# Two FiLM-conditioned attention layers over four batches, both masked

A Trainium2 kernel in raw Bass, and a series of changes to it. Each change is traced through the code, then its result is given.

Five engine streams run in one block: DMAs on sync, small statistics and splits on GpSimd, activations on the scalar engine, reductions and normalisation on the vector engine, and matmuls and transposes on the tensor engine. In layer 1 each `turn(pre, att_b, post)` runs 16 steps that overlap the projections of one batch, the attention of the batch before it and the output stage of the batch before that. Layer 1 gives the eight PSUM banks fixed roles in those turns: `SCORES` from bank 0, `MAXIMA` from 3, then `OUTPUT`, `TURNED` and `SIDE`. Every cross-engine order is an explicit semaphore wait, and a counted signal asks for `b * self.per_batch + k`. The last batch leaves the turns through `last_post`, which uses the separate `tail` semaphores.

## The inputs

The reference program's inputs, by name, type and shape:

~~~text
x: float32 [4, 512, 256]
cond_2048: float32 [4, 512]
mask_BxSx1_fk1: float32 [4, 512, 1]
mask_BxS_ff1: float32 [4, 512]
L0_cond_ln_w: float32 [256]
L0_cond_ln_b: float32 [256]
L0_cond_Wq: float32 [256, 256]
L0_cond_bq: float32 [256]
L0_cond_Wk: float32 [256, 256]
L0_cond_bk: float32 [256]
L0_cond_Wv: float32 [256, 256]
L0_cond_bv: float32 [256]
L0_cond_W_emb: float32 [512, 512]
L0_cond_b_emb: float32 [512]
L0_cond_ln2_w: float32 [256]
L0_cond_ln2_b: float32 [256]
L0_cond_W_out: float32 [256, 256]
L0_cond_b_out: float32 [256]
L1_cond_norm_w: float32 [256]
L1_cond_norm_b: float32 [256]
L1_cond_q_w: float32 [256, 256]
L1_cond_q_b: float32 [256]
L1_cond_k_w: float32 [256, 256]
L1_cond_k_b: float32 [256]
L1_cond_v_w: float32 [256, 256]
L1_cond_v_b: float32 [256]
L1_cond_emb_w: float32 [512, 512]
L1_cond_emb_b: float32 [512]
L1_cond_sb_norm_w: float32 [256]
L1_cond_sb_norm_b: float32 [256]
L1_cond_out_w: float32 [256, 256]
L1_cond_out_b: float32 [256]
~~~

## The kernel

This version passes the check below. Parts that the changes do not touch are left out, as marked.

~~~python
from contextlib import ExitStack
import numpy as np
import concourse.bass as bass
from concourse import mybir
P = 128
B, T, D, TE = 4, 512, 256, 512
NT = T // P
KT = D // P
H0, DH0 = 8, 32
H1, DH1 = 16, 16
G, HG = 4, 4
EPS = 1e-5
MASKED = 1.0e6
N_COLS = 46
SPLIT = 6 * DH1
R_MASK = SPLIT
R_MAX = R_MASK + 3
K_MAX = R_MAX
K_EXP = R_MAX + 2
PROBS = 2
PLACES_Q = (slice(0, 3), slice(3, 5), slice(5, 6))
PLACES_K = (slice(1, 6, 2), slice(2, 5, 2), slice(0, 1))
F32 = mybir.dt.float32
BF16 = mybir.dt.bfloat16
ALU = mybir.AluOpType
ACT = mybir.ActivationFunctionType
AX = mybir.AxisListType
# ... lines 28 to 30 left out
    def at(self, b, k):
        return b * self.per_batch + k
# ... lines 33 to 39 left out
def build(nc, a, out):
    with ExitStack() as ctx:
        def sb(name, shape, dt=F32):
            return ctx.enter_context(nc.sbuf_tensor(name, shape, dt))
        def sem(name):
            return ctx.enter_context(nc.semaphore(name))
        def counted(name, per_batch):
            return Signal(sem(name), per_batch)
# ... lines 48 to 80 left out
        film = by_batch[:, 0:8, :].rearrange("p (i c f) b -> p i c f b", i=2, c=2)
        minus_half = sb("minus_half", [P, NT])
        eps_col = sb("eps_col", [P, NT])
        x = sb("x", [P, B, NT, D])
        xn = [sb("xn_in", [P, NT, D]), sb("xn_mid", [P, NT, D])]
        xn_t = [sb(f"xn_t{i}", [P, KT, T]) for i in range(2)]
        stats = [sb(f"stats{i}", [P, NT, 6]) for i in range(2)]
        mean_var = [sb(f"mean_var{i}", [P, NT, 2]) for i in range(2)]
        var_eps = [sb(f"var_eps{i}", [P, NT]) for i in range(2)]
        rstd = [sb(f"rstd{i}", [P, NT]) for i in range(2)]
        spare = sb("spare", [P, 8])
        film_now = sb("film_now", [P, 2 * KT])
        mask_now = sb("mask_now", [P, NT])
        half_h = sb("half_h", [P, KT, T])
        tanh_h = sb("tanh_h", [P, KT, T])
        y = sb("y", [P, NT, D])
        mask1_part = sb("mask1_part", [B, 3, T], BF16)
        qk = sb("qk", [P, KT, 2, T])
        qk_rest = sb("qk_rest", [P, KT, 2, T])
        qk_part = sb("qk_part", [P, 3, KT, 2, T], BF16)
# ... lines 101 to 107 left out
        k_stack = sb("k_stack", [P, H1, T], BF16)
        v_sum = sb("v_sum", [P, NT, D])
        v1 = sb("v1", [P, NT, H1, 32])
        row_max = sb("row_max", [P, G, NT, HG])
        max_rest = sb("max_rest", [P, G, NT, HG])
        max_part = sb("max_part", [P, G, NT, 2, HG], BF16)
        max_row = sb("max_row", [2 * HG, G, T], BF16)
        o_sb = sb("o_sb", [P, 2, T])
        o_rec = sb("o_rec", [P, G, NT, HG])
        probs_room = probs[:, :, :, :].rearrange("p a b t -> p (a b t)")
        in_probs = lambda at, n: probs_room[:, at * T:(at + n) * T]
        qv = in_probs(0, 4).rearrange("p (n d) -> p n d", d=2 * D)
        k_exp = in_probs(4, KT).rearrange("p (f t) -> p f t", t=T)
        q_exp = in_probs(6, 2).rearrange("p (n d) -> p n d", d=D)
        q_t = sb("q_t", [P, KT, T])
        k_tok = sb("k_tok", [P, NT, D])
        mask0_wide = sb("mask0_wide", [P, T])
        att = sb("att", [P, KT, P])
        k_negmax = sb("k_negmax", [P, KT])
# ... lines 127 to 131 left out
        ps = ctx.enter_context(nc.psum_tensor("ps", [P, 8, 512], F32))
        scratch = nc.dram_tensor("scratch", (KT, 2, SPLIT, P // DH1, T), BF16, kind="Internal").ap()
        mask1_scratch = nc.dram_tensor("mask1_scratch", (B, 3, T), BF16, kind="Internal").ap()
        SCORES = 0
        MAXIMA = 3
        OUTPUT = 5
        TURNED = 6
        SIDE = 7
        loads = ("cols", "ident", "x_first", "w_k0_qv0", "vectors", "masks", "w_qkv1", "w_emb", "w_out", "x_rest")
        loaded = {name: sem(f"loaded_{name}") for name in loads}
        s_tanh_c, s_cond_t, s_wide, s_ident_bf = sem("s_tanh_c"), sem("s_cond_t"), sem("s_wide"), sem("s_ident_bf")
        s_bias0_ps, s_weights0, s_bias1_ps, s_setup = sem("s_bias0_ps"), sem("s_weights0"), sem("s_bias1_ps"), sem("s_setup")
        s_setup_pool, s_setup_dve = sem("s_setup_pool"), sem("s_setup_dve")
        s_v1_clear, s_bias1_read = sem("s_v1_clear"), sem("s_bias1_read")
        s_last = sem("s_last")
        s_part_ps, s_part = sem("s_part_ps"), sem("s_part")
        s_mask_parts, s_mask_kept = sem("s_mask_parts"), sem("s_mask_kept")
        stats_ready = [counted(f"stats_ready{i}", 1) for i in range(4)]
        rstd_ready = [counted(f"rstd_ready{i}", 1) for i in range(4)]
        xn_ready = [counted(f"xn_ready{i}", NT) for i in range(4)]
        tp_ready = [counted(f"tp_ready{i}", KT) for i in range(4)]
        xnt_ready = [counted(f"xnt_ready{i}", KT) for i in range(2)]
        half_ready = [counted(f"half_ready{i}", KT) for i in range(2)]
# ... lines 155 to 198 left out
        y1_done = counted("y1_done", G)
        stored = counted("stored", 16)
        dve_a = counted("dve_a", 7)
        dve_b = counted("dve_b", 5)
        dve_pre = counted("dve_pre", 1)
        dve_att = counted("dve_att", 2 * G)
        norm_y = counted("norm_y", G)
        dve_post = counted("dve_post", 2)
        mask_now_ready = counted("mask_now_ready", 1)
        pool_norm = [counted(f"pool_norm{i}", 1) for i in range(4)]
        SETUP_POOL = 4
        STEPS = G * NT
        tail = {name: sem(f"tail_{name}") for name in ("sum", "stats", "var", "rstd", "xn", "tp", "half", "tanh", "silu", "out", "x")}
        half_of = lambda j: slice(j * T // 2, (j + 1) * T // 2)
        OUT_BANKS = (4, SIDE)
        XN_POST, OUT_AT = (5, 6), (9, 10)
        PRE_AT = {1: ("xn", 0), 2: ("xn", 1), 3: ("qk", 0), 4: ("qk", 1), 7: ("qk", 2), 8: ("qk", 3), 11: ("v", 0), 12: ("v", 1)}
        SECOND_PART = {6: 0, 10: 1}
        FIRST_PRE_AT = {1: ("qk", 2), 2: ("qk", 3), 3: ("v", 0), 4: ("v", 1)}
        FIRST_SECOND_PART = {4: 1}
        FIRST_MAXIMA = 4
        block = ctx.enter_context(nc.Block())
        rows = lambda v: v.rearrange("(c p) n -> p c n", p=P)
        tokens_of = lambda b: x[:, bass.ds(b, 1), :, :].rearrange("p a n d -> p (a n) d")
        def first(b):
            return isinstance(b, int) and b == 0
        TURN_AT, ATT_AT, Y_AT, NORM_AT, XN_AT, SILU_AT, LAST_AT = 0, 1, 2, 3, 4, 5, 6
        EARLY_BANK = 5
# ... lines 227 to 256 left out
        def _(sp):
# ... lines 258 to 310 left out
            def turn(pre, att_b, post, beside=lambda s: None):
                if att_b is not None:
                    if not first(att_b):
                        sp.wait_ge(s_ps.sem, s_ps.at(att_b - 1, STEPS * HG))
                    load_stack(att_b, 3)
                    load_max(att_b, 1)
                if pre is not None:
                    keep(pre, 0, 0)
                if att_b is not None:
                    load_max(att_b, 2)
                if pre is not None:
                    keep(pre, 0, 1)
                    keep(pre, 0, 2)
                    if att_b is None:
                        sp.wait_ge(s_mask_kept, 16)
                        sp.wait_ge(s_setup_pool, SETUP_POOL)
                    else:
                        sp.wait_ge(s_ps.sem, s_ps.at(att_b, NT * HG))
                    load_stack(pre, 0)
                    keep(pre, 1, 0)
                    if att_b is not None:
                        sp.wait_ge(s_ps.sem, s_ps.at(att_b, 2 * NT * HG))
                    load_stack(pre, 1)
                if att_b is not None:
                    load_max(att_b, 3)
                if pre is not None:
                    keep(pre, 1, 1)
                    keep(pre, 1, 2)
                if post is not None:
                    sp.wait_ge(x_ready[1].sem, x_ready[1].at(post, 2))
                    sp.dma_start(out[post].rearrange("(n p) d -> p n d", p=P), tokens_of(post)).then_inc(stored.sem, 16)
                if pre is not None:
                    if att_b is not None:
                        sp.wait_ge(s_ps.sem, s_ps.at(att_b, 3 * NT * HG))
                    load_stack(pre, 2)
                    load_max(pre, 0)
# ... lines 347 to 353 left out
            sp.wait_ge(s_last, 2 * 16)
        @block.gpsimd
        def _(pool):
            k0 = [0]
            def link(instruction):
                k0[0] += 1
                instruction.then_inc(s_setup_pool, 1)
                pool.wait_ge(s_setup_pool, k0[0])
            link(nc.gpsimd.memset(minus_half[:, :], -0.5))
            link(nc.gpsimd.memset(eps_col[:, :], EPS))
            def clear():
                link(nc.gpsimd.memset(q_stack[SPLIT:P, :, :], 1.0))
                link(nc.gpsimd.memset(k_stack[SPLIT:P, :, :], 1.0))
                assert k0[0] == SETUP_POOL
                pool.wait_ge(loaded["masks"], 2 * 16)
                link(nc.gpsimd.tensor_scalar(mask1_rest[:, 0, :], mask1_rows, 1.0, MASKED, ALU.subtract, ALU.mult))
                link(nc.gpsimd.tensor_copy(mask1_part[:, 0, :], mask1_rest[:, 0, :]))
                link(nc.gpsimd.tensor_tensor(mask1_rest[:, 1, :], mask1_rest[:, 0, :], mask1_part[:, 0, :], ALU.subtract))
                link(nc.gpsimd.tensor_copy(mask1_part[:, 1, :], mask1_rest[:, 1, :]))
                link(nc.gpsimd.tensor_tensor(mask1_rest[:, 2, :], mask1_rest[:, 1, :], mask1_part[:, 1, :], ALU.subtract))
                nc.gpsimd.tensor_copy(mask1_part[:, 2, :], mask1_rest[:, 2, :]).then_inc(s_mask_parts, 1)
            def norm(i, b):
                m = i % 2
                pool.wait_ge(stats_ready[i].sem, stats_ready[i].at(b, 1))
                nc.gpsimd.tensor_tensor(var_eps[m][:, :], mean_var[m][:, :, 1], eps_col[:, :], ALU.add).then_inc(pool_norm[i].sem, 1)
                pool.wait_ge(pool_norm[i].sem, pool_norm[i].at(b, 1))
                nc.gpsimd.tensor_tensor(rstd[m][:, :], var_eps[m][:, :], minus_half[:, :], ALU.pow).then_inc(rstd_ready[i].sem, 1)
            def plus_bias(layer, b):
                pool.wait_ge(xn_ready[2 * layer].sem, xn_ready[2 * layer].at(b, NT))
                nc.gpsimd.tensor_tensor(spare[:, 4:5], eps_col[:, 0:1], eps_col[:, 0:1], ALU.add)
                nc.gpsimd.tensor_tensor(tokens_of(b), tokens_of(b), bias_out[:, layer:layer + 1, :].to_broadcast([P, NT, D]),
                                        ALU.add).then_inc(plus_ready[layer].sem, 1)
            def split(b, f):
                pool.wait_ge(part0_ready.sem, part0_ready.at(b, f + 1))
                nc.gpsimd.tensor_tensor(qk_rest[:, f, :, :], qk[:, f, :, :], qk_part[:, 0, f, :, :], ALU.subtract
                                        ).then_inc(rest_ready.sem, 1)
                pool.wait_ge(part1_ready.sem, part1_ready.at(b, f + 1))
                nc.gpsimd.tensor_tensor(qk_part[:, 2, f, :, :], qk_rest[:, f, :, :], qk_part[:, 1, f, :, :], ALU.subtract
                                        ).then_inc(part2_ready.sem, 1)
            def stage_a(b):
                norm(0, b)
                pool.wait_ge(loaded["vectors"], 16)
                plus_bias(0, b)
                pool.wait_ge(plus_ready[0].sem, plus_ready[0].at(b, 1))
                clear()
                pool.wait_ge(loaded["x_rest"], 16)
            def both(b, early=False):
                norm(0, b + 1)
# ... lines 402 to 411 left out
            def turn(pre, att_b, post, beside=lambda s: None):
                if pre is not None and not first(pre):
                    norm(2, pre)
                for s in range(STEPS):
                    beside(s)
                if post is not None:
                    norm(3, post)
                if pre is not None:
                    if not first(pre):
                        split(pre, 0)
                    plus_bias(1, pre)
                    split(pre, 1)
            def last_post():
                for j in range(2):
                    two = slice(2 * j, 2 * j + 2)
                    pool.wait_ge(tail["stats"], j + 1)
                    nc.gpsimd.tensor_tensor(var_eps[1][:, two], mean_var[1][:, two, 1], eps_col[:, two], ALU.add).then_inc(tail["var"], 1)
                    pool.wait_ge(tail["var"], j + 1)
                    nc.gpsimd.tensor_tensor(rstd[1][:, two], var_eps[1][:, two], minus_half[:, two], ALU.pow).then_inc(tail["rstd"], 1)
                    pool.wait_ge(tail["rstd"], j + 1)
            layer1(pool, turn, last_b, last_post)
        @block.scalar
        def _(act):
            act.wait_ge(loaded["cols"], 16)
            nc.scalar.activation(cond_tanh[:, :, :], cond, ACT.Tanh, scale=0.5).then_inc(s_tanh_c, 1)
            def take_xn_t(layer, b, f, bank):
                act.wait_ge(tp_ready[2 * layer].sem, tp_ready[2 * layer].at(b, f + 1))
                nc.scalar.copy(xn_t[layer][:, f, :], ps[:, bank, :]).then_inc(xnt_ready[layer].sem, 1)
            def modulate(layer, b, f, bank):
                act.wait_ge(tp_ready[2 * layer + 1].sem, tp_ready[2 * layer + 1].at(b, f + 1))
                nc.scalar.activation(half_h[:, f, :], ps[:, bank, :], ACT.Identity, bias=film_now[:, KT + f:KT + f + 1],
                                     scale=film_now[:, f:f + 1]).then_inc(half_ready[layer].sem, 1)
            def tanh(layer, b):
                act.wait_ge(half_ready[layer].sem, half_ready[layer].at(b, KT))
                nc.scalar.activation(tanh_h[:, :, :], half_h[:, :, :], ACT.Tanh).then_inc(tanh_ready[layer].sem, 1)
            def take_qk(b, f, side, bank):
                act.wait_ge(qk_ps.sem, qk_ps.at(b, 2 * f + side + 1))
                nc.scalar.activation(qk[:, f, side, :], ps[:, bank, :], ACT.Identity, bias=bias_col[:, 1 + side, f:f + 1]
# ... lines 450 to 463 left out
            def a_half(b, j):
# ... lines 465 to 469 left out
                nc.scalar.activation(q_exp[:, 2 * j:2 * j + 2, :], qv[:, 2 * j:2 * j + 2, 0:D], ACT.Exp
                                     ).then_inc(q_exp_ready.sem, 1)
            def b_take(b, bank, q_bank):
                act.wait_ge(k_tok_ps.sem, k_tok_ps.at(b, 1))
                nc.scalar.copy(k_tok[:, :, :], ps[:, bank:bank + 2, :]).then_inc(k_tok_ready.sem, 1)
                act.wait_ge(q_t_ps.sem, q_t_ps.at(b, 1))
                nc.scalar.copy(q_t[:, :, :], ps[:, q_bank:q_bank + 2, :]).then_inc(q_t_ready.sem, 1)
# ... lines 477 to 511 left out
            def last_b(s):
                if s == TURN_AT:
                    b_take(B - 1, 0, 2)
                if s == XN_AT:
                    modulated(B - 1, (0, 1))
            def exponential(b, s, hh):
                u = HG * s + hh
                act.wait_ge(s_ps.sem, s_ps.at(b, u + 1))
# ... lines 520 to 531 left out
            def mask_v(b, n):
# ... lines 533 to 537 left out
                nc.scalar.activation(v1[:, n, :, 0:DH1], v_sum[:, n, :].rearrange("p (h l) -> p h l", l=DH1), ACT.Copy,
                                     scale=mask_now[:, n:n + 1]).then_inc(v1_ready.sem, 1)
            def take_o(b, g):
                act.wait_ge(probs_used.sem, probs_used.at(b, NT * (g + 1)))
                if g >= 2:
                    act.wait_ge(o_tp_ps.sem, o_tp_ps.at(b, g - 1))
                elif not first(b):
                    act.wait_ge(o_tp_ps.sem, o_tp_ps.at(b - 1, G + g - 1))
                nc.scalar.copy(o_sb[:, g % 2, :], ps[:, OUTPUT, :]).then_inc(o_copied.sem, 1)
            def read_side(pre, post, s):
                if post is not None and s in XN_POST:
# ... lines 549 to 551 left out
                if pre is not None:
# ... lines 553 to 555 left out
                    if what == "qk":
                        take_qk(pre, k // 2, k % 2, SIDE)
                        if k % 2 == 1:
                            first_part(pre, k // 2)
                    seconds = FIRST_SECOND_PART if first(pre) else SECOND_PART
                    if s in seconds:
                        second_part(pre, seconds[s])
            def turn(pre, att_b, post, beside=lambda s: None):
                for s in range(STEPS):
                    beside(s)
                    for hh in range(HG):
                        if att_b is not None:
                            exponential(att_b, s, hh)
                        if hh == 0:
                            read_side(pre, post, s - 1)
                        if hh == 2 and att_b is not None and s in (4, 8, 12):
                            take_o(att_b, s // NT - 1)
                        if hh == 2 and post is not None and s == 0:
                            take_o(post, G - 1)
                        row_b, row_g = rows_turned_at(pre, att_b, s)
                        if hh == 2 and row_b is not None:
                            take_max_row(row_b, row_g)
                        if hh == 2 and pre is not None and s >= STEPS - 2:
                            mask_v(pre, s - (STEPS - 2))
                        if hh == 3 and att_b is not None and s <= 1:
                            mask_v(att_b, 2 + s)
            def last_post():
                take_o(B - 1, G - 1)
                for j in range(2):
                    for f in range(KT):
                        act.wait_ge(tail["tp"], KT * j + f + 1)
                        nc.scalar.activation(half_h[:, f, half_of(j)], ps[:, KT * j + f, 0:T // 2], ACT.Identity,
                                             bias=film_now[:, KT + f:KT + f + 1], scale=film_now[:, f:f + 1]
                                             ).then_inc(tail["half"], 1)
                    act.wait_ge(tail["half"], KT * (j + 1))
                    nc.scalar.activation(tanh_h[:, :, half_of(j)], half_h[:, :, half_of(j)], ACT.Tanh).then_inc(tail["tanh"], 1)
            layer1(act, turn, last_b, last_post)
        @block.vector
        def _(dve):
            k0 = [0]
            def link(instruction):
                k0[0] += 1
                instruction.then_inc(s_setup_dve, 1)
                dve.wait_ge(s_setup_dve, k0[0])
            def weights0():
                dve.wait_ge(loaded["cols"], 16)
                nc.vector.tensor_copy(ln_b_wide[:, :, :, :], ln_b[:, :, :].unsqueeze(3).to_broadcast([P, 2, KT, P])
                                      ).then_inc(s_wide, 1)
                dve.wait_ge(s_tanh_c, 1)
                link(nc.vector.memset(cond_t[:, :, :], 0.0))
                now = cond_t[:, :, 0:B]
                link(nc.vector.scalar_tensor_tensor(now, cond_tanh[:, :, :], 1.0, cond, ALU.add, ALU.mult))
                nc.vector.tensor_scalar(now, now, 0.5, None, ALU.mult).then_inc(s_cond_t, 1)
            def gains(layer, weights):
                for f in range(KT):
# ... lines 611 to 643 left out
            def mean_and_variance(i, b):
                m = i % 2
                nc.vector.tensor_copy(spare[:, i:i + 1], stats[m][:, 0, 0:1])
                for n in range(NT):
                    last = nc.vector.bn_aggr(mean_var[m][:, n, :], stats[m][:, n, :])
                last.then_inc(stats_ready[i].sem, 1)
            def norm_stats(i, b, src, step):
# ... lines 651 to 653 left out
                mean_and_variance(i, b)
            def norm_tile(i, b, src, n):
                m = i % 2
                if n == 0:
                    dve.wait_ge(stats_ready[i].sem, stats_ready[i].at(b, 1))
                    dve.wait_ge(rstd_ready[i].sem, rstd_ready[i].at(b, 1))
                nc.vector.tensor_scalar(xn[m][:, n, :], src[:, n, :], mean_var[m][:, n, 0:1], rstd[m][:, n:n + 1],
                                        ALU.subtract, ALU.mult).then_inc(xn_ready[i].sem, 1)
            def norm_apply(i, b, src):
                for n in range(NT):
                    norm_tile(i, b, src, n)
            def silu(layer, b, f):
                if f == 0:
                    dve.wait_ge(tanh_ready[layer].sem, tanh_ready[layer].at(b, 1))
                nc.vector.scalar_tensor_tensor(tanh_h[:, f, :], tanh_h[:, f, :], 1.0, half_h[:, f, :],
                                               ALU.add, ALU.mult).then_inc(silu_ready[layer].sem, 1)
            def residual(layer, b, j, bank):
                if j == 0:
                    dve.wait_ge(plus_ready[layer].sem, plus_ready[layer].at(b, 1))
                dve.wait_ge(out_ps[layer].sem, out_ps[layer].at(b, j + 1))
                tiles = x[:, bass.ds(b, 1), 2 * j:2 * j + 2, :].rearrange("p a n d -> p (a n) d")
                nc.vector.tensor_tensor(tiles, ps[:, bank, :].rearrange("p (n d) -> p n d", d=D), tiles,
                                        ALU.add).then_inc(x_ready[layer].sem, 1)
            def this_batch(dst, first, count, b):
                return nc.vector.tensor_copy(dst, by_batch[:, first:first + count, bass.ds(b, 1)].rearrange("p a b -> p (a b)"))
            class A:
# ... lines 680 to 707 left out
            class Bst:
                def __init__(self, b, bank, wide):
                    self.b, self.step, self.bank, self.wide = b, Chain(dve, dve_b, b), bank, wide
                def attention(self):
# ... lines 712 to 730 left out
                def silu(self):
                    for f in range(KT):
                        silu(0, self.b, f)
# ... lines 734 to 794 left out
            def maximum(b, g, m, n):
                i = (g * HG + m) * NT + n
                dve.wait_ge(a_ps.sem, a_ps.at(b, i + 1))
                nc.vector.tensor_reduce(row_max[:, g, n, m:m + 1], ps[:, MAXIMA + i % 2, :], AX.X, ALU.max
                                        ).then_inc(a_read.sem, 1)
# ... lines 800 to 807 left out
            def normalise(b, g):
                step = Chain(dve, norm_y, b)
                step.k = g
                dve.wait_ge(o_tp_ps.sem, o_tp_ps.at(b, g + 1))
                o = ps[:, TURNED, :].rearrange("p (n h c) -> p n h c", n=NT, h=HG)
                step(nc.vector.reciprocal(o_rec[:, g, :, :], o[:, :, :, DH1]))
                nc.vector.tensor_tensor(
                    y[:, :, g * HG * DH1:(g + 1) * HG * DH1].rearrange("p n (h l) -> p n h l", l=DH1),
                    o[:, :, :, 0:DH1], o_rec[:, g, :, :].unsqueeze(3).to_broadcast([P, NT, HG, DH1]), ALU.mult
                ).then_inc(y1_done.sem, 1)
# ... lines 818 to 824 left out
            def read_side(pre, post, s):
                if post is not None and s in OUT_AT:
                    residual(1, post, OUT_AT.index(s), SIDE)
                if pre is not None and piece(pre, s)[0] == "v":
                    take_v(pre, piece(pre, s)[1])
            def between(pre, att_b, post, s, n):
# ... lines 831 to 842 left out
                if post is not None:
                    if s == 1 and n == 3:
                        normalise(post, G - 1)
                    if s == 3:
                        if n == 0:
                            dve.wait_ge(y1_done.sem, y1_done.at(post, G))
                        last = token_stats(3, y, n)
                        if n == NT - 1:
                            step = Chain(dve, dve_post, post)
                            step(last)
                            mean_and_variance(3, post)
                            step(this_batch(film_now[:, :], 2 * KT, 2 * KT, post))
                    if s == 4:
                        norm_tile(3, post, y, n)
                    if s == OUT_AT[0] - 1 and n in (1, 3):
                        silu(1, post, n // 2)
                if att_b is not None:
                    if s in (5, 9, 13) and n == 1:
                        normalise(att_b, s // NT - 1)
            def turn(pre, att_b, post, beside=lambda s: None):
                for s in range(STEPS):
                    beside(s)
                    b, g, m = maxima_at(pre, att_b, s)
                    for n in range(NT):
                        if b is not None:
                            maximum(b, g, m, n)
                        between(pre, att_b, post, s, n)
                    if b is not None and m == HG - 1:
                        split_max(b, g)
            def last_post():
# ... lines 873 to 884 left out
                for j in range(2):
                    dve.wait_ge(tail["stats"], j + 1)
                    dve.wait_ge(tail["rstd"], j + 1)
                    for n in (2 * j, 2 * j + 1):
                        nc.vector.tensor_scalar(xn[1][:, n, :], y[:, n, :], mean_var[1][:, n, 0:1], rstd[1][:, n:n + 1],
                                                ALU.subtract, ALU.mult).then_inc(tail["xn"], 1)
                for j in range(2):
                    dve.wait_ge(tail["tanh"], j + 1)
                    nc.vector.scalar_tensor_tensor(tanh_h[:, :, half_of(j)], tanh_h[:, :, half_of(j)], 1.0,
                                                   half_h[:, :, half_of(j)], ALU.add, ALU.mult).then_inc(tail["silu"], 1)
                dve.wait_ge(plus_ready[1].sem, plus_ready[1].at(b, 1))
                for j in range(2):
                    dve.wait_ge(tail["out"], j + 1)
                    tiles = x[:, b, 2 * j:2 * j + 2, :]
                    nc.vector.tensor_tensor(tiles, ps[:, OUT_BANKS[j], :].rearrange("p (n d) -> p n d", d=D), tiles,
                                            ALU.add).then_inc(tail["x"], 1)
            layer1(dve, turn, last_b, last_post)
        @block.tensor
        def _(pe):
            mm = nc.tensor.matmul
            def bias_column(to, wt, layer):
                for o in range(KT):
                    for f in range(KT):
                        last = mm(to[:, o:o + 1], wt[:, f, o * P:(o + 1) * P], ln_b[:, layer, f:f + 1],
                                  start=(f == 0), stop=(f == KT - 1))
                return last
            def bias_row(to, wt, layer):
                for f in range(KT):
                    last = mm(to, ln_b_wide[:, layer, f, :], wt[:, f, :], start=(f == 0), stop=(f == KT - 1))
                return last
            def rest_of_setup():
                pe.wait_ge(qv_read.sem, 1)
# ... lines 917 to 929 left out
                for i in range(2):
                    pe.wait_ge(s_part, i + 1)
                    for o in range(4):
                        q = (i * 4 + o) * B
                        mm(ps[:, 4, q:q + B], cond_part[:, i, o * P:(o + 1) * P], sum_batches, start=True, stop=True)
                pe.wait_ge(s_part, 3)
                for o in range(KT):
                    last = mm(ps[:, 4, 32 + o:32 + 2 * KT:KT], bias_part[:, o * P:(o + 1) * P], sum_sides, start=True, stop=True)
                last.then_inc(s_bias1_ps, 1)
                pe.wait_ge(loaded["w_out"], 2 * 16)
                pe.wait_ge(s_bias1_read, 1)
            pe.wait_ge(loaded["cols"], 16)
            pe.wait_ge(s_wide, 1)
            pe.wait_ge(loaded["w_k0_qv0"], 3 * 16)
            bias_column(ps[:, 4, 0:KT], w_k0, 0)
            bias_row(ps[:, 5, :], w_qv0, 0).then_inc(s_bias0_ps, 1)
            pe.wait_ge(loaded["ident"], 16)
            def turn_xn(i, b, f, bank):
                for n in range(NT):
                    if f == 0:
                        pe.wait_ge(xn_ready[i].sem, xn_ready[i].at(b, n + 1))
                    last = nc.tensor.transpose(ps[:, bank, n * P:(n + 1) * P], xn[i % 2][:, n, f * P:(f + 1) * P], ident)
                last.then_inc(tp_ready[i].sem, 1)
            def turn_half(i, b, f, bank, half):
                for n in (2 * half, 2 * half + 1):
                    if f == 0:
                        pe.wait_ge(xn_ready[i].sem, xn_ready[i].at(b, n + 1))
                    last = nc.tensor.transpose(ps[:, bank, n * P:(n + 1) * P], xn[i % 2][:, n, f * P:(f + 1) * P], ident)
                if half == 1:
                    last.then_inc(tp_ready[i].sem, 1)
            def qk_half(k, bank, half):
                wt, o = (w_q1, w_k1)[k % 2], k // 2
                last = mm(ps[:, bank, :], wt[:, half, o * P:(o + 1) * P], xn_t[1][:, half, :],
                          start=(half == 0), stop=(half == KT - 1))
                if half == 1:
                    last.then_inc(qk_ps.sem, 1)
            def features(bank, wt, o):
                for f in range(KT):
                    last = mm(ps[:, bank, :], wt[:, f, o * P:(o + 1) * P], xn_t[0][:, f, :], start=(f == 0), stop=(f == KT - 1))
                return last
            def tokens(out_cols, left, wt, n, width):
                for f in range(KT):
                    last = mm(out_cols, left[:, f, n * P:(n + 1) * P], wt[:, f, 0:width], start=(f == 0), stop=(f == KT - 1))
                return last
            def project_out(layer, b, j, bank):
                pe.wait_ge(silu_ready[layer].sem, silu_ready[layer].at(b, KT))
                for n in (2 * j, 2 * j + 1):
# ... lines 977 to 985 left out
            def a_qv(b, tiles):
                for n in tiles:
                    if n >= 2:
                        pe.wait_ge(k_max_ready.sem, k_max_ready.at(b, n - 1))
                    tokens(ps[:, n, :], xn_t[0], w_qv0, n, 2 * D).then_inc(qv_ps.sem, 1)
            def b_turn(b, bank, q_bank):
                pe.wait_ge(k_exp_ready.sem, k_exp_ready.at(b, KT))
                pe.wait_ge(q_exp_ready.sem, q_exp_ready.at(b, 1))
# ... lines 994 to 1002 left out
                last.then_inc(q_t_ps.sem, 1)
            def b_attention(b, bank):
                pe.wait_ge(k_tok_ready.sem, k_tok_ready.at(b, 1))
                pe.wait_ge(v0_ready.sem, v0_ready.at(b, NT))
# ... lines 1007 to 1057 left out
            pe.wait_ge(s_setup, 1)
            pe.wait_ge(s_setup_pool, SETUP_POOL)
            def last_b(s):
                if s == TURN_AT:
# ... lines 1062 to 1070 left out
            def maximum(b, g, m, n):
                h = g * HG + m
                if m == 0 and n == 0:
                    pe.wait_ge(stack_loaded[g].sem, stack_loaded[g].at(b, 3 * 16))
                i = h * NT + n
                if i >= 2:
                    pe.wait_ge(a_read.sem, a_read.at(b, i - 1))
                elif not first(b):
                    pe.wait_ge(a_read.sem, a_read.at(b - 1, STEPS * HG + i - 1))
                mm(ps[:, MAXIMA + i % 2, :], q_stack[0:K_MAX, h, n * P:(n + 1) * P], k_stack[0:K_MAX, h, :],
                   start=True, stop=True).then_inc(a_ps.sem, 1)
            def turn_max(b, g):
                pe.wait_ge(max_part_ready.sem, max_part_ready.at(b, g + 1))
# ... lines 1084 to 1092 left out
                last.then_inc(max_row_ps.sem, 1)
            def scores(b, s, hh):
                g, m = divmod(s, NT)
                if m == 0 and hh == 0:
                    pe.wait_ge(max_loaded[g].sem, max_loaded[g].at(b, 32))
                u = HG * s + hh
                if u >= 3:
                    pe.wait_ge(probs_ready.sem, probs_ready.at(b, u - 2))
                elif not first(b):
                    last_in_bank = max(v for v in range(STEPS * HG) if v % 3 == u)
                    pe.wait_ge(probs_ready.sem, probs_ready.at(b - 1, last_in_bank + 1))
                mm(ps[:, SCORES + u % 3, :], k_stack[0:K_EXP, g * HG + hh, m * P:(m + 1) * P], q_stack[0:K_EXP, g * HG + hh, :],
                   start=True, stop=True).then_inc(s_ps.sem, 1)
            def weigh(b, s):
                g, m = divmod(s, NT)
                if g == 0:
                    pe.wait_ge(v1_ready.sem, v1_ready.at(b, m + 1))
                if m == 0:
                    if g >= 1:
                        pe.wait_ge(o_copied.sem, o_copied.at(b, g))
                    elif not first(b):
                        pe.wait_ge(o_copied.sem, o_copied.at(b - 1, G))
                for hh in range(HG):
                    pe.wait_ge(probs_ready.sem, probs_ready.at(b, HG * s + hh + 1))
                    last = mm(ps[32 * hh:32 * hh + 32, OUTPUT, :], v1[:, m, g * HG + hh, :], probs[:, s % PROBS, hh, :],
                              start=(m == 0), stop=(m == NT - 1))
                last.then_inc(probs_used.sem, 1)
            def turn_o(b, g):
                pe.wait_ge(o_copied.sem, o_copied.at(b, g + 1))
                if g < G - 1:
                    pe.wait_ge(max_row_ready.sem, max_row_ready.at(b, g + 2))
                elif isinstance(b, int) and b == B - 1:
                    pe.wait_ge(y1_done.sem, y1_done.at(b, G - 1))
                else:
                    pe.wait_ge(max_row_ready.sem, max_row_ready.at(b + 1, 1))
                for n in range(NT):
                    last = nc.tensor.transpose(ps[:, TURNED, n * P:(n + 1) * P], o_sb[:, g % 2, n * P:(n + 1) * P], ident)
                last.then_inc(o_tp_ps.sem, 1)
            def side(pre, post, s, half):
                if pre is not None:
                    what, k = piece(pre, s)
                    if what == "xn":
                        if half == 0 and k == 1:
                            pe.wait_ge(xnt_ready[1].sem, xnt_ready[1].at(pre, 1))
                        if half == 0 and k == 0:
                            pe.wait_ge(v_sum_ready.sem, v_sum_ready.at(pre - 1, 2))
                        turn_half(2, pre, k, SIDE, half)
                    if what == "qk":
                        if half == 0:
                            if k == 0:
                                pe.wait_ge(xnt_ready[1].sem, xnt_ready[1].at(pre, 2))
                            else:
                                pe.wait_ge(qk_ready.sem, qk_ready.at(pre, k))
                            if k == 2 and post is not None:
                                pe.wait_ge(half_ready[1].sem, half_ready[1].at(post, 2))
                            if k == 2 and first(pre):
                                pe.wait_ge(x_ready[0].sem, x_ready[0].at(B - 2, 2))
                        qk_half(k, SIDE, half)
                    if what == "v":
                        if half == 0 and k == 0:
                            pe.wait_ge(qk_ready.sem, qk_ready.at(pre, 4))
                            if post is not None:
                                pe.wait_ge(x_ready[1].sem, x_ready[1].at(post, 2))
                        if half == 0 and k == 1:
                            pe.wait_ge(v_sum_ready.sem, v_sum_ready.at(pre, 1))
                        last = tokens(ps[:, SIDE, half * D:(half + 1) * D], xn_t[1], w_v1, 2 * k + half, D)
                        if half == 1:
                            last.then_inc(v_ps.sem, 1)
                if post is not None:
                    if s in XN_POST:
                        f = XN_POST.index(s)
                        if half == 0 and f == 1:
                            pe.wait_ge(half_ready[1].sem, half_ready[1].at(post, 1))
                        if half == 0 and f == 0 and pre is not None:
                            pe.wait_ge(qk_ready.sem, qk_ready.at(pre, 2))
                        turn_half(3, post, f, SIDE, half)
                    if s in OUT_AT:
                        j = OUT_AT.index(s)
                        if half == 0 and j == 0:
                            pe.wait_ge(silu_ready[1].sem, silu_ready[1].at(post, KT))
                            if pre is not None:
                                pe.wait_ge(qk_ready.sem, qk_ready.at(pre, 4))
                        if half == 0 and j == 1:
                            pe.wait_ge(x_ready[1].sem, x_ready[1].at(post, 1))
                        last = tokens(ps[:, SIDE, half * D:(half + 1) * D], tanh_h, w_out[1], 2 * j + half, D)
                        if half == 1:
                            last.then_inc(out_ps[1].sem, 1)
            def turn(pre, att_b, post, beside=lambda s: None):
                for s in range(STEPS):
                    beside(s)
                    b, g, m = maxima_at(pre, att_b, s)
                    for hh in range(HG):
                        if att_b is not None:
                            scores(att_b, s, hh)
                        if b is not None:
                            maximum(b, g, m, hh)
                        if hh == 0:
                            side(pre, post, s - 1, 1)
                            if att_b is not None and s in (5, 9, 13):
                                turn_o(att_b, s // NT - 1)
                            if post is not None and s == 1:
                                turn_o(post, G - 1)
                        if hh == 2:
                            if att_b is not None and s >= 1:
                                weigh(att_b, s - 1)
                            if post is not None and s == 0:
                                weigh(post, STEPS - 1)
                        if hh == 1:
                            row_b, row_g = rows_turned_at(pre, att_b, s)
                            if row_b is not None:
                                turn_max(row_b, row_g)
                        if hh == 3:
                            side(pre, post, s, 0)
            def last_post():
                b = B - 1
                weigh(b, STEPS - 1)
                turn_o(b, G - 1)
                for j in range(2):
                    for f in range(KT):
                        for n in (2 * j, 2 * j + 1):
                            pe.wait_ge(tail["xn"], n + 1)
                            last = nc.tensor.transpose(ps[:, KT * j + f, (n % 2) * P:(n % 2 + 1) * P],
                                                       xn[1][:, n, f * P:(f + 1) * P], ident)
                        last.then_inc(tail["tp"], 1)
                for j in range(2):
                    pe.wait_ge(tail["silu"], j + 1)
                    for n in (2 * j, 2 * j + 1):
                        last = tokens(ps[:, OUT_BANKS[j], (n % 2) * D:(n % 2 + 1) * D], tanh_h, w_out[1], n, D)
                    last.then_inc(tail["out"], 1)
            layer1(pe, turn, last_b, last_post)
_INS = ['x', 'mask_BxSx1_fk1', 'mask_BxS_ff1', 'L0_cond_Wq', 'L0_cond_Wk', 'L0_cond_Wv', 'L0_cond_W_emb', 'L0_cond_W_out',
        'L1_cond_q_w', 'L1_cond_k_w', 'L1_cond_v_w', 'L1_cond_emb_w', 'L1_cond_out_w']
def kernel(**inputs):
    import numpy as np
# ... lines 1227 to 1247 left out
    aps = {name: nc.dram_tensor(f"in_{name}", v.shape, mybir.dt.from_np(v.dtype), kind="ExternalInput").ap()
           for name, v in arrays.items()}
    out = nc.dram_tensor("out_0", (B, T, D), F32, kind="ExternalOutput").ap()
# ... lines 1251 to 1254 left out
~~~

## The check

Each version is built for the chip and then run in the instruction-level simulator with its race detector on. The run must end, and the outputs must be finite and agree with the reference within bounds. A version can fail by a data race (a PSUM bank conflict among them), a semaphore race, a deadlock, NaN or inf, wrong values, a read of memory that it has not written, or a refusal by the build. The simulator fills memory that was never written with NaN and refuses most reads of bytes that still belong to an earlier tile.

## Change 1, to the kernel above

~~~diff
--- before.py
+++ after.py
@@ -88,6 +88,9 @@
         mean_var = [sb(f"mean_var{i}", [P, NT, 2]) for i in range(2)]
         var_eps = [sb(f"var_eps{i}", [P, NT]) for i in range(2)]
         rstd = [sb(f"rstd{i}", [P, NT]) for i in range(2)]
+        mean_rstd = sb("mean_rstd", [P, NT])
+        shift = sb("shift", [P, NT])
+        minus_one = sb("minus_one", [P, NT])
         spare = sb("spare", [P, 8])
         film_now = sb("film_now", [P, 2 * KT])
         mask_now = sb("mask_now", [P, NT])
@@ -205,8 +208,8 @@
         norm_y = counted("norm_y", G)
         dve_post = counted("dve_post", 2)
         mask_now_ready = counted("mask_now_ready", 1)
-        pool_norm = [counted(f"pool_norm{i}", 1) for i in range(4)]
-        SETUP_POOL = 4
+        pool_norm = [counted(f"pool_norm{i}", 3 if i == 3 else 1) for i in range(4)]
+        SETUP_POOL = 5
         STEPS = G * NT
         tail = {name: sem(f"tail_{name}") for name in ("sum", "stats", "var", "rstd", "xn", "tp", "half", "tanh", "silu", "out", "x")}
         half_of = lambda j: slice(j * T // 2, (j + 1) * T // 2)
@@ -361,6 +364,7 @@
                 pool.wait_ge(s_setup_pool, k0[0])
             link(nc.gpsimd.memset(minus_half[:, :], -0.5))
             link(nc.gpsimd.memset(eps_col[:, :], EPS))
+            link(nc.gpsimd.memset(minus_one[:, :], -1.0))
             def clear():
                 link(nc.gpsimd.memset(q_stack[SPLIT:P, :, :], 1.0))
                 link(nc.gpsimd.memset(k_stack[SPLIT:P, :, :], 1.0))
@@ -377,7 +381,15 @@
                 pool.wait_ge(stats_ready[i].sem, stats_ready[i].at(b, 1))
                 nc.gpsimd.tensor_tensor(var_eps[m][:, :], mean_var[m][:, :, 1], eps_col[:, :], ALU.add).then_inc(pool_norm[i].sem, 1)
                 pool.wait_ge(pool_norm[i].sem, pool_norm[i].at(b, 1))
-                nc.gpsimd.tensor_tensor(rstd[m][:, :], var_eps[m][:, :], minus_half[:, :], ALU.pow).then_inc(rstd_ready[i].sem, 1)
+                root = nc.gpsimd.tensor_tensor(rstd[m][:, :], var_eps[m][:, :], minus_half[:, :], ALU.pow)
+                if i < 3:
+                    root.then_inc(rstd_ready[i].sem, 1)
+                    return
+                root.then_inc(pool_norm[i].sem, 1)
+                pool.wait_ge(pool_norm[i].sem, pool_norm[i].at(b, 2))
+                nc.gpsimd.tensor_tensor(mean_rstd[:, :], mean_var[m][:, :, 0], rstd[m][:, :], ALU.mult).then_inc(pool_norm[i].sem, 1)
+                pool.wait_ge(pool_norm[i].sem, pool_norm[i].at(b, 3))
+                nc.gpsimd.tensor_tensor(shift[:, :], mean_rstd[:, :], minus_one[:, :], ALU.mult).then_inc(rstd_ready[i].sem, 1)
             def plus_bias(layer, b):
                 pool.wait_ge(xn_ready[2 * layer].sem, xn_ready[2 * layer].at(b, NT))
                 nc.gpsimd.tensor_tensor(spare[:, 4:5], eps_col[:, 0:1], eps_col[:, 0:1], ALU.add)
@@ -568,6 +580,11 @@
                             exponential(att_b, s, hh)
                         if hh == 0:
                             read_side(pre, post, s - 1)
+                        if post is not None and s == 4:
+                            if hh == 0:
+                                act.wait_ge(rstd_ready[3].sem, rstd_ready[3].at(post, 1))
+                            nc.scalar.activation(xn[1][:, hh, :], y[:, hh, :], ACT.Identity, bias=shift[:, hh:hh + 1],
+                                                 scale=rstd[1][:, hh:hh + 1]).then_inc(xn_ready[3].sem, 1)
                         if hh == 2 and att_b is not None and s in (4, 8, 12):
                             take_o(att_b, s // NT - 1)
                         if hh == 2 and post is not None and s == 0:
@@ -852,11 +869,11 @@
                             step(last)
                             mean_and_variance(3, post)
                             step(this_batch(film_now[:, :], 2 * KT, 2 * KT, post))
-                    if s == 4:
-                        norm_tile(3, post, y, n)
                     if s == OUT_AT[0] - 1 and n in (1, 3):
                         silu(1, post, n // 2)
                 if att_b is not None:
+                    if s == 5 and n == 1 and post is not None:
+                        dve.wait_ge(xn_ready[3].sem, xn_ready[3].at(post, NT))
                     if s in (5, 9, 13) and n == 1:
                         normalise(att_b, s // NT - 1)
             def turn(pre, att_b, post, beside=lambda s: None):
~~~

The change moves the layer-1 post normalisation from `norm_tile` on the vector engine to a scalar-engine activation, with `shift` computed by `norm` from `minus_one`. Two things are to be checked: whether later vector writes to `y` and `mean_var[1]` stay behind the reads for `post`, and whether the increments of `pool_norm[3]` and `s_setup_pool` match every count waited for.

The four activations at `s == 4` read `y`, one per `hh`, and each adds 1 to `xn_ready[3]`. In a turn with both batches, the vector engine first overwrites `y` in `normalise(att_b, s // NT - 1)` at `s == 5`, directly behind `dve.wait_ge(xn_ready[3].sem, xn_ready[3].at(post, NT))`. That value is post * 4 + 4, so all four activations are complete. `mean_var[1]` is read on GpSimd by the `var_eps` add and the `mean_rstd` product. The `shift` instruction waits for that product, then raises `rstd_ready[3]`, which the activation at `hh == 0` waits for. The same vector wait therefore covers both reads before `mean_and_variance(3, post)` runs in the next turn. `xn[1]` is rewritten behind the scalar engine's own earlier waits for `tp_ready` in `modulate`, which follow the transposes that read its previous contents.

For `i == 3`, `norm` adds 1 to `pool_norm[3]` for `var_eps`, for `root` and for `mean_rstd`: three per batch, matching the new count and the waits for 1, 2 and 3. For `i < 3` it adds one, with a count of one. `link` runs three times before `clear` and twice inside it ahead of the assert, giving 5, the value of `SETUP_POOL` that the tensor and sync engines wait for.

Verdict: it passes the check.

Result: the version passed the check.

## Change 2, to the kernel above

This one passes the check and is taken as given; some later changes start from it.

~~~diff
--- before.py
+++ after.py
@@ -114,6 +114,7 @@
         max_row = sb("max_row", [2 * HG, G, T], BF16)
         o_sb = sb("o_sb", [P, 2, T])
         o_rec = sb("o_rec", [P, G, NT, HG])
+        zeros = sb("zeros", [P, T], BF16)
         probs_room = probs[:, :, :, :].rearrange("p a b t -> p (a b t)")
         in_probs = lambda at, n: probs_room[:, at * T:(at + n) * T]
         qv = in_probs(0, 4).rearrange("p (n d) -> p n d", d=2 * D)
@@ -142,6 +143,7 @@
         s_tanh_c, s_cond_t, s_wide, s_ident_bf = sem("s_tanh_c"), sem("s_cond_t"), sem("s_wide"), sem("s_ident_bf")
         s_bias0_ps, s_weights0, s_bias1_ps, s_setup = sem("s_bias0_ps"), sem("s_weights0"), sem("s_bias1_ps"), sem("s_setup")
         s_setup_pool, s_setup_dve = sem("s_setup_pool"), sem("s_setup_dve")
+        s_zeros = sem("s_zeros")
         s_v1_clear, s_bias1_read = sem("s_v1_clear"), sem("s_bias1_read")
         s_last = sem("s_last")
         s_part_ps, s_part = sem("s_part_ps"), sem("s_part")
@@ -211,6 +213,7 @@
         tail = {name: sem(f"tail_{name}") for name in ("sum", "stats", "var", "rstd", "xn", "tp", "half", "tanh", "silu", "out", "x")}
         half_of = lambda j: slice(j * T // 2, (j + 1) * T // 2)
         OUT_BANKS = (4, SIDE)
+        WARM = (14, 0, 1, 12, 4)
         XN_POST, OUT_AT = (5, 6), (9, 10)
         PRE_AT = {1: ("xn", 0), 2: ("xn", 1), 3: ("qk", 0), 4: ("qk", 1), 7: ("qk", 2), 8: ("qk", 3), 11: ("v", 0), 12: ("v", 1)}
         SECOND_PART = {6: 0, 10: 1}
@@ -597,6 +600,7 @@
                 k0[0] += 1
                 instruction.then_inc(s_setup_dve, 1)
                 dve.wait_ge(s_setup_dve, k0[0])
+            nc.vector.memset(zeros[:, :], 0.0).then_inc(s_zeros, 1)
             def weights0():
                 dve.wait_ge(loaded["cols"], 16)
                 nc.vector.tensor_copy(ln_b_wide[:, :, :, :], ln_b[:, :, :].unsqueeze(3).to_broadcast([P, 2, KT, P])
@@ -902,6 +906,11 @@
         @block.tensor
         def _(pe):
             mm = nc.tensor.matmul
+            def keep_warm(count, bank):
+                for _ in range(count):
+                    mm(ps[:, bank, :], zeros[:, 0:P], zeros[:, :], start=True, stop=True)
+            pe.wait_ge(s_zeros, 1)
+            keep_warm(WARM[0], 7)
             def bias_column(to, wt, layer):
                 for o in range(KT):
                     for f in range(KT):
@@ -938,6 +947,7 @@
                 last.then_inc(s_bias1_ps, 1)
                 pe.wait_ge(loaded["w_out"], 2 * 16)
                 pe.wait_ge(s_bias1_read, 1)
+                keep_warm(WARM[1], 5)
             pe.wait_ge(loaded["cols"], 16)
             pe.wait_ge(s_wide, 1)
             pe.wait_ge(loaded["w_k0_qv0"], 3 * 16)
@@ -1186,6 +1196,8 @@
                             scores(att_b, s, hh)
                         if b is not None:
                             maximum(b, g, m, hh)
+                            if att_b is None:
+                                keep_warm(WARM[2], 2)
                         if hh == 0:
                             side(pre, post, s - 1, 1)
                             if att_b is not None and s in (5, 9, 13):
@@ -1207,6 +1219,7 @@
                 b = B - 1
                 weigh(b, STEPS - 1)
                 turn_o(b, G - 1)
+                keep_warm(WARM[3], OUTPUT)
                 for j in range(2):
                     for f in range(KT):
                         for n in (2 * j, 2 * j + 1):
@@ -1214,6 +1227,7 @@
                             last = nc.tensor.transpose(ps[:, KT * j + f, (n % 2) * P:(n % 2 + 1) * P],
                                                        xn[1][:, n, f * P:(f + 1) * P], ident)
                         last.then_inc(tail["tp"], 1)
+                keep_warm(WARM[4], OUTPUT)
                 for j in range(2):
                     pe.wait_ge(tail["silu"], j + 1)
                     for n in (2 * j, 2 * j + 1):
~~~

## Change 3, on top of change 2

~~~diff
--- before.py
+++ after.py
@@ -1196,8 +1196,6 @@
                             scores(att_b, s, hh)
                         if b is not None:
                             maximum(b, g, m, hh)
-                            if att_b is None:
-                                keep_warm(WARM[2], 2)
                         if hh == 0:
                             side(pre, post, s - 1, 1)
                             if att_b is not None and s in (5, 9, 13):
~~~

The change removes the `keep_warm(WARM[2], 2)` call that followed `maximum` in the tensor engine's `turn` when `att_b` is `None`. Two things are to be checked: whether no later reader or wait depends on what those matmuls left in bank 2, and whether the remaining `keep_warm` calls write only banks whose contents are no longer needed.

`keep_warm` loops over `mm(ps[:, bank, :], zeros[:, 0:P], zeros[:, :], start=True, stop=True)` with no `then_inc`, so the removed call contributed to no semaphore and no wait loses a count. Each of its matmuls was a closed group of zeros times zeros. In turns with `att_b`, bank 2 is filled by `scores` where `u % 3` is 2, itself `start=True, stop=True`, which overwrites the bank whatever it held. `WARM` keeps five entries, so `WARM[3]` and `WARM[4]` remain 12 and 4.

`keep_warm(WARM[0], 7)` stands ahead of every other matmul in the tensor stream, so bank 7 holds no result yet. `WARM[1]` is 0, which gives no trips. The last two calls write bank `OUTPUT`, which is 5, behind `turn_o(b, G - 1)` in `last_post`. Its `pe.wait_ge(o_copied.sem, o_copied.at(b, g + 1))` asks for 3 * 4 + 4 = 16, and the sixteenth increment is the copy in `take_o(B - 1, G - 1)`. The rest of the tail works in banks 0 to 3 and in `OUT_BANKS`, 4 and 7, so bank 5 is free.

Verdict: it passes the check.

Result: the version passed the check.

## Change 4, to the kernel above

~~~diff
--- before.py
+++ after.py
@@ -857,6 +857,8 @@
                     if s == OUT_AT[0] - 1 and n in (1, 3):
                         silu(1, post, n // 2)
                 if att_b is not None:
+                    if s == 5 and n == 1 and post is not None:
+                        dve.wait_ge(xn_ready[3].sem, xn_ready[3].at(post, NT))
                     if s in (5, 9, 13) and n == 1:
                         normalise(att_b, s // NT - 1)
             def turn(pre, att_b, post, beside=lambda s: None):
~~~

The change adds a vector-engine wait on `xn_ready[3]` in `between`, ahead of `normalise` at `s == 5`, `n == 1`, when `post` is present. Two things are to be checked: whether all `NT` increments for `post` can arrive without anything the vector engine issues after the wait, and whether the count from `xn_ready[3].at(post, NT)` equals what `norm_tile` has produced by then.

The increments come from `norm_tile(3, post, y, n)`, which `between` issues at `s == 4` for `n` 0 to 3. Those four instructions stand ahead of the new wait in the vector stream. At `n == 0`, `norm_tile` waits for `stats_ready[3]`, raised by `mean_and_variance(3, post)` at `s == 3`, and for `rstd_ready[3]`, raised by GpSimd's `norm(3, post)` from those statistics. Both were needed at `s == 4` already, so the vector engine has passed them when it reaches `s == 5`. Once issued, the four `tensor_scalar` instructions only have to finish, and each adds its 1 on completion. The new wait needs no vector instruction behind it.

`xn_ready` is counted with `NT` per batch, so `xn_ready[3].at(post, NT)` is post * 4 + 4. Batches before `post` gave four increments each and `post` gives four: 4 for batch 0, 8 for batch 1, 12 for batch 2. Batch `B - 1` counts on `tail["xn"]` and does not enter this sum. The wait is met exactly by the fourth tile, takes nothing from the semaphore, and leaves `turn_half` its own counts.

Verdict: it passes the check.

Result: the version passed the check.

## Change 5, on top of change 2

~~~diff
--- before.py
+++ after.py
@@ -1219,7 +1219,6 @@
                 b = B - 1
                 weigh(b, STEPS - 1)
                 turn_o(b, G - 1)
-                keep_warm(WARM[3], OUTPUT)
                 for j in range(2):
                     for f in range(KT):
                         for n in (2 * j, 2 * j + 1):
~~~

The change removes the `keep_warm(WARM[3], OUTPUT)` call that stood between `turn_o` and the tail transposes in the tensor engine's `last_post`. Two things are to be checked: whether the tail transposes into banks 0 to 3 are ordered by their own waits, and whether `keep_warm(WARM[4], OUTPUT)` still comes after `take_o` has read bank `OUTPUT`.

The tail transposes write banks `KT * j + f`, 0 to 3, and each follows `pe.wait_ge(tail["xn"], n + 1)`. Banks 0 to 2 last held scores. `weigh(b, STEPS - 1)` has waited for `probs_ready` up to 4 * 15 + 4 = 64 in this batch, the signal `scores` itself uses to reuse a bank. Bank 3 last held the maximum with `i` = 62, read by a `tensor_reduce` in the vector engine's `turn`. The tiles that raise `tail["xn"]` come later, in `last_post`, on a queue that the Trainium skill's page on PSUM calls strict FIFO; the `y` that they read also rests on that group's maxima, through `turn_max` and `max_loaded`. The removed matmuls wrote only bank 5 and raised no semaphore, so these waits keep every count.

`take_o(B - 1, G - 1)` copies `ps[:, OUTPUT, :]` and adds 1 to `o_copied`. `turn_o(b, G - 1)` waits for `o_copied.at(b, g + 1)`, which is 3 * 4 + 4 = 16, before its own transposes. `keep_warm(WARM[4], OUTPUT)` stands behind that wait and behind the tail transposes in the tensor stream, so the copy is complete before bank 5 is overwritten.

Verdict: it passes the check.

Result: the version passed the check.

## Change 6, on top of change 1

~~~diff
--- before.py
+++ after.py
@@ -208,8 +208,8 @@
         norm_y = counted("norm_y", G)
         dve_post = counted("dve_post", 2)
         mask_now_ready = counted("mask_now_ready", 1)
-        pool_norm = [counted(f"pool_norm{i}", 3 if i == 3 else 1) for i in range(4)]
-        SETUP_POOL = 5
+        pool_norm = [counted(f"pool_norm{i}", 1) for i in range(4)]
+        SETUP_POOL = 4
         STEPS = G * NT
         tail = {name: sem(f"tail_{name}") for name in ("sum", "stats", "var", "rstd", "xn", "tp", "half", "tanh", "silu", "out", "x")}
         half_of = lambda j: slice(j * T // 2, (j + 1) * T // 2)
@@ -364,7 +364,6 @@
                 pool.wait_ge(s_setup_pool, k0[0])
             link(nc.gpsimd.memset(minus_half[:, :], -0.5))
             link(nc.gpsimd.memset(eps_col[:, :], EPS))
-            link(nc.gpsimd.memset(minus_one[:, :], -1.0))
             def clear():
                 link(nc.gpsimd.memset(q_stack[SPLIT:P, :, :], 1.0))
                 link(nc.gpsimd.memset(k_stack[SPLIT:P, :, :], 1.0))
@@ -869,6 +868,8 @@
                             step(last)
                             mean_and_variance(3, post)
                             step(this_batch(film_now[:, :], 2 * KT, 2 * KT, post))
+                    if s == 4:
+                        norm_tile(3, post, y, n)
                     if s == OUT_AT[0] - 1 and n in (1, 3):
                         silu(1, post, n // 2)
                 if att_b is not None:
~~~

The change restores the `norm_tile(3, post, y, n)` call, sets `pool_norm` back to one per batch and `SETUP_POOL` to 4, and removes the `minus_one` memset. Two things are to be checked: whether `minus_one` is written before `norm` reads it, and whether `xn[1]`, `xn_ready[3]` and `pool_norm[3]` get only the writes and increments per batch that their waits assume.

In the version it starts from, `minus_one` is written by one instruction, `link(nc.gpsimd.memset(minus_one[:, :], -1.0))`, which the diff deletes. The branch of `norm` for `i == 3` is untouched and still issues `nc.gpsimd.tensor_tensor(shift[:, :], mean_rstd[:, :], minus_one[:, :], ALU.mult)`. `link` now runs four times up to the assert, which equals `SETUP_POOL`, so the build goes through. For `post` 0 the waits on `pool_norm[3]` ask for 0 * 1 + 1, 2 and 3, and the `var_eps`, `root` and `mean_rstd` instructions supply exactly 3. GpSimd therefore reaches the `shift` product and reads `minus_one`, which was never written.

The second place holds further faults. From batch 1 on, `at(1, 1)` is 2 while the count is already 3, so that wait orders nothing. `xn[1]` also gets two writers at `s == 4`, the activation and `norm_tile`, with eight increments of `xn_ready[3]` per batch. These come later: both writers wait for `rstd_ready[3]`, which only the `shift` instruction raises for `i == 3`. The unwritten read is met first.

Verdict: it reads memory that it has not written, or goes out of bounds.

Result: the version read memory that it had not written, or went out of bounds.

~~~text
RuntimeError: Attempt to read data for sbuf tensor minus_one (id: 45) accessed memory that's uninitialized
~~~
